# A change to a kernel

A Trainium2 kernel in raw Bass. Each change is traced through the code before it is run; then its result is given, and at the end why.

## The inputs

From the reference program:

~~~python
kernel_name = 'mk_recurrent_d2_jaxref_r8_3c6b36'
~~~

The reference program's inputs, by name, type and shape:

~~~text
L0_attn_x: float32 [4, 512, 256]
L0_attn_W_q: float32 [256, 256]
L0_attn_W_kv: float32 [256, 256]
L0_attn_W_o: float32 [256, 256]
L0_ffn_router_w: float32 [64, 256]
L0_ffn_w_gate: float32 [64, 256, 96]
L0_ffn_w_up: float32 [64, 256, 96]
L0_ffn_w_down: float32 [64, 96, 256]
L1_attn_norm_w: float32 [256]
L1_attn_wq: float32 [2048, 256]
L1_attn_wk: float32 [2048, 256]
L1_attn_wv: float32 [2048, 256]
L1_attn_wo: float32 [256, 2048]
L1_attn_qA: float32 [16, 256]
L1_attn_qB: float32 [2048, 16]
L1_attn_kA: float32 [16, 256]
L1_attn_kB: float32 [2048, 16]
L1_attn_vA: float32 [16, 256]
L1_attn_vB: float32 [2048, 16]
L1_attn_oA: float32 [16, 2048]
L1_attn_oB: float32 [256, 16]
L1_ffn_gate_w: float32 [16, 256]
L1_ffn_sgate_w: float32 [1, 256]
L1_ffn_w13: float32 [16, 352, 256]
L1_ffn_w2: float32 [16, 256, 176]
L1_ffn_shared_gate_up_w: float32 [1408, 256]
L1_ffn_shared_down_w: float32 [256, 704]
~~~

## The kernel

This version passes the check below. Parts that the changes do not touch are left out, as marked.

~~~python
from contextlib import ExitStack
import concourse.bass as bass
import numpy as np
from concourse import mybir
F32 = mybir.dt.float32
BF16 = mybir.dt.bfloat16
U32 = mybir.dt.uint32
I32 = mybir.dt.int32
ALU = mybir.AluOpType
ACT = mybir.ActivationFunctionType
AX = mybir.AxisListType
P = 128
T = 2048
NB, SEQ, D = 4, 512, 256
NT = T // P
TPB = SEQ // P
DC = D // P
# ... lines 18 to 26 left out
SCALE = DH ** -0.5
RMS_EPS = 1e-6
# ... lines 29 to 34 stand in the diff
    c = {}
    c["ident"] = np.eye(P)
    c["tri"] = (s[:, None] <= s[None, :])
    c["tri_strict"] = (s[:, None] < s[None, :])
    c["iota"] = np.tile(s[None, :], (P, 1))
    c["pid"] = s[:, None]
    c["tile_id"] = np.tile(np.arange(NT)[None, :], (P, 1))
# ... lines 42 to 48 left out
    back = f / 4 / np.sqrt(2)
# ... lines 50 to 61 left out
def build(nc, io, dbg):
    ctx = ExitStack()
    with ctx:
        def sb(name, shape, dt=F32):
            return ctx.enter_context(nc.sbuf_tensor(name, shape, dt))
        def sem(name):
            return ctx.enter_context(nc.semaphore(name))
        def dram(name, shape, dt=F32):
            return nc.dram_tensor(name, shape, dt, kind="ExternalOutput" if name in dbg else "Internal").ap()
# ... lines 71 to 76 stand in the diff
        tri = sb("tri", [P, P])
        ones = sb("ones", [P, P])
        zrow = sb("zrow", [1, 512])
        tri_bf = sb("tri_bf", [P, P], BF16)
        ones_bf = sb("ones_bf", [P, P], BF16)
        iota = sb("iota", [P, P])
        iota_bf = sb("iota_bf", [P, P], BF16)
        pid = sb("pid", [P, 1])
        tile_id = sb("tile_id", [P, NT])
        x_sb = sb("x_sb", [P, NT, D])
        s_sb = sb("s_sb", [P, NT, D])
        stat6 = sb("stat6", [P, NT, 6])
        st = sb("st", [P, 8, NT])
        rstd, nmr, rms, tmpa, tmpb, var = (st[:, k, :] for k in range(6))
# ... lines 91 to 95 left out
        wv_sb = sb("wv_sb", [P, DC, H1 * DH])
        wo_sb = sb("wo_sb", [P, H1, D])
        dest = sb("dest", [P, NT, K0], U32)
        w8 = sb("w8", [P, NT, K0])
        e8 = sb("e8", [P, NT, K0])
        pos8 = sb("pos8", [P, NT, K0])
# ... lines 102 to 108 stand in the diff
            def __init__(self):
                self.at = 0
# ... lines 111 to 125 left out
        ps = [ctx.enter_context(nc.psum_tensor(f"ps{k}", [P, 512], F32)) for k in range(8)]
# ... lines 127 to 129 left out
        def rest(eng, name):
            eng.sem_inc(turn[name], 1)
        def stage_end(eng, k):
            eng.drain().then_inc(stage, 1)
            eng.wait_ge(stage, 5 * (k + 1))
        CR = 2
        def done(eng, s, t, per=1, cr=CR):
            eng.wait_ge(s, (t + 1 + cr) * per)
        def free(eng, s, t, per=1, cr=CR):
            eng.wait_ge(s, (t + 1) * per)
        AHEAD = 4
        def upto(eng, s, k):
            eng.wait_ge(s, k + 1 + AHEAD)
        names = {}
        def loop_sem(name, by, per=1, cr=CR):
            s = sem(name)
            names.setdefault(by, []).append((s, per * cr))
            return s
        class Landed:
            def __init__(self, name, n=1, buffers=2):
                self.s = [loop_sem(f"{name}{u}", "sp", 16 * n, 1) for u in range(buffers)]
                self.n, self.buffers = n, buffers
            def done(self, eng, t, u):
                eng.wait_ge(self.s[u], 16 * self.n // self.buffers * (t - u) + 32 * self.n)
            def free(self, eng, t, u):
                eng.wait_ge(self.s[u], 16 * self.n // self.buffers * (t - u) + 16 * self.n)
# ... lines 156 to 196 left out
        yg_in = [sem(f"yg_in{u}") for u in range(2)]
        zeroed = sem("zeroed")
        mix_done = loop_sem("mix_done", "dve")
# ... lines 200 to 213 stand in the diff
        swap_rd = loop_sem("swap_rd", "act", 1, AHEAD)
        cos_rd = loop_sem("cos_rd", "dve", 1, AHEAD)
        sin_done = loop_sem("sin_done", "pool", 1, AHEAD)
        rope_done = loop_sem("rope_done", "dve", 1, AHEAD)
        v_ps = loop_sem("v_ps", "pe", 1, AHEAD)
        v_rd = loop_sem("v_rd", "act", 1, AHEAD)
        sc_ps = loop_sem("sc_ps", "pe", 1, AHEAD)
        sm_done = loop_sem("sm_done", "dve", 1, AHEAD)
        pe_done = loop_sem("pe_done", "act", 1, AHEAD)
        pn_done = loop_sem("pn_done", "pool", 1, AHEAD)
        rs_done = loop_sem("rs_done", "dve", 1, AHEAD)
        pt_ps = loop_sem("pt_ps", "pe", 1, AHEAD)
        pt_rd = loop_sem("pt_rd", "dve", 1, AHEAD)
        ot_ps = loop_sem("ot_ps", "pe", 1, AHEAD)
        ot_rd = loop_sem("ot_rd", "dve", 1, AHEAD)
# ... lines 229 to 242 stand in the diff
        RW = Region()
        w0_raw = RW.take(P, 3, DC, D)
        fwd = RW.take(P, DC, D)
        back = RW.take(P, DC, D)
# ... lines 247 to 295 left out
        R5 = Region()
        xn2 = R5.take(P, 2, D)
        hh2 = R5.take(P, 2, D)
        tr5 = R5.take(P, 2, 2, DC, P)
# ... lines 300 to 312 stand in the diff
        mask0 = R6.take(P, KW)
        mask1 = R6.take(P, KW)
        wqk = [R6.take(P, 2, DC, 512) for _ in range(2)]
# ... lines 316 to 327 left out
        oT = [R6.take(P, GH, SEQ) for _ in range(2)]
        R7 = Region()
# ... lines 330 to 341 stand in the diff
            with eng.Fori(0, NPAIR - 1) as i:
                body(i, False)
            body(NPAIR - 1, True)
        def flat(a):
            return a.rearrange("p a b -> p (a b)")
        def row(a):
            return a.rearrange("p a b -> p (a b)")
# ... lines 349 to 362 stand in the diff
        def _(sp):
            credit(sp, "sp")
            for t, name in ((ident, "ident"), (tri, "tri"), (iota, "iota"), (pid, "pid"), (tile_id, "tile_id")):
                sp.dma_start(t[:, :], io[name]).then_inc(consts_in, 16)
            for k, name in enumerate(("wq0", "wkv0", "wo0T")):
                sp.dma_start(w0_raw[:, k], io[name].rearrange("(c p) n -> p c n", p=P)).then_inc(w0_in, 16)
            sp.dma_start(fwd, io["fwd"].rearrange("(c p) n -> p c n", p=P)).then_inc(w0_in, 16)
# ... lines 370 to 374 left out
            for j, (wn, an, bn) in enumerate((("wqT", "qA", "qBT"), ("wkT", "kA", "kBT"), ("wvT", "vA", "vBT"))):
                dst = wqk_raw[:, j] if j < 2 else wv_sb[:, :, :]
# ... lines 377 to 410 left out
            stage_end(sp, 3)
            stage_end(sp, 4)
# ... lines 413 to 422 stand in the diff
                sp.dma_start(dst, io[name]).then_inc(tabs_in, 16)
# ... lines 424 to 428 left out
            with sp.Fori(1, NPAIR) as i:
                for gg in range(2):
                    upto(sp, proj_mm, 2 * GH * (2 * i + gg - 1) - 1)
                    load_group(2 * i + gg, 2 * (i % 2) + gg, i // 2, gg)
            stage_end(sp, 6)
# ... lines 434 to 452 stand in the diff
        def _(pe):
# ... lines 454 to 485 left out
            def front(t, u):
                done(pe, xn_ready, t)
                free(pe, xnT_rd, t)
                for c in range(DC):
                    last = pe.transpose(ps[u][:, c * P:(c + 1) * P], xn[:, u, c * P:(c + 1) * P], ident[:, :])
                last.then_inc(xnT_ps, 1)
                done(pe, xnT_rd, t)
                free(pe, pos_rd, t)
                for c in range(DC):
                    pe.matmul(ps[4 + u][:, 0:E0], xnT[:, u, c], rtT[:, c, :], start=(c == 0), stop=(c == DC - 1))
                for c in range(DC):
                    last = pe.matmul(ps[2 + u][:, :], xnT[:, u, c], wqkv0[:, c, :], start=(c == 0), stop=(c == DC - 1))
                last.then_inc(qkv_ps, 1)
            def back_(t, u):
                done(pe, ohe_ready, t)
                done(pe, lg_rd, t)
                for k in range(K0):
                    pe.matmul(ps[4 + u][:, E0:2 * E0], tri_bf[:, :], ohe[:, u, k], start=(k == 0), stop=(k == K0 - 1))
                for k in range(K0):
                    last = pe.matmul(ps[4 + u][:, 2 * E0:3 * E0], ones_bf[:, :], ohe[:, u, k], start=(k == 0), stop=(k == K0 - 1))
                last.then_inc(pos_ps, 1)
                done(pe, oh_ready, t)
                for k in range(K0):
                    last = pe.matmul(ps[6][:, 0:2 * PAIRS], ohlo[:, u, k], tab_rhs[:, u, k], start=False, stop=False,
                                     skip_group_check=True)
                last.then_inc(tab_mm, 1)
# ... lines 512 to 564 left out
            def front5(t, u):
                done(pe, xn2_ready, t)
                free(pe, tr5_rd, t)
                for k, a in ((0, hh2), (1, xn2)):
# ... lines 569 to 582 stand in the diff
                    upto(pe, swap_rd, 2 * h + s - 2)
# ... lines 584 to 656 left out
                        output(n, 2 * (i % 2) + gg, gg, 0 if last_pair and gg else 1)
# ... lines 658 to 693 stand in the diff
            for n in range(24):
# ... lines 695 to 697 left out
                nc.scalar.activation(a, a, ACT.Copy, scale=norm_w[:, m:m + 1]).then_inc(lora_scaled, 1)
# ... lines 699 to 701 left out
            def front(t, u):
                free(act, xnT_ps, t)
                xn_stored.free(act, t, u)
                nc.scalar.activation(xn[:, u], row(x_sb[:, bass.ds(t, 1), :]), ACT.Identity,
                                     bias=nmr[:, bass.ds(t, 1)], scale=rstd[:, bass.ds(t, 1)]).then_inc(xn_ready, 1)
                done(act, xnT_ps, t)
                free(act, qkv_ps, t)
                nc.scalar.activation(flat(xnT[:, u]), ps[u][:, 0:D], ACT.Copy).then_inc(xnT_rd, 1)
                done(act, qkv_ps, t)
                free(act, exp_done, t)
                free(act, oh_ready, t)
                nc.scalar.activation(lg[:, u], ps[4 + u][:, 0:E0], ACT.Copy).then_inc(lg_rd, 1)
                nc.scalar.activation(row(qkv[:, bass.ds(t, 1), :]), ps[2 + u][:, :], ACT.Copy).then_inc(qkv_rd, 1)
            def back_(t, u):
                done(act, top_ready, t)
                nc.scalar.activation(junk[:, u], lg[:, u], ACT.Exp, bias=negm[:, u], accum_out=zsum[:, bass.ds(t, 1)])
                nc.scalar.activation(row(e8[:, bass.ds(t, 1), :]), mx[:, u], ACT.Exp, bias=negm[:, u]).then_inc(exp_done, 1)
# ... lines 719 to 741 left out
            with act.Fori(0, NT // 2) as i:
                for u in range(2):
# ... lines 744 to 746 left out
                    nc.scalar.activation(g0[:, u], mix[:, u], ACT.Silu).then_inc(g_ready, 1)
            act.wait_ge(var_ready, 2)
            nc.scalar.activation(tmpa, var, ACT.Sqrt).then_inc(std_ready, 1)
# ... lines 750 to 774 stand in the diff
                    k = 2 * h + s
                    upto(act, cos_rd, k)
                    upto(act, rope_done, k - 2)
                    nc.scalar.activation(qk_s[0:64, s], ps[s][64:P, :], ACT.Copy)
                    nc.scalar.activation(qk_s[64:P, s], ps[s][0:64, :], ACT.Copy).then_inc(swap_rd, 1)
# ... lines 780 to 795 left out
            def pair(i, last_pair):
                for k in range(2 * GH):
# ... lines 798 to 802 left out
                    if not (last_pair and gg):
# ... lines 804 to 834 stand in the diff
                nc.vector.tensor_copy(wo0[:, m, :], ps[2 + m][:, 0:D])
            dve.wait_ge(lora_in, 16 * 13)
            for n in range(24):
# ... lines 838 to 840 left out
                nc.vector.scalar_tensor_tensor(a, ps[4 + n % 4][:, :], 1.0 / RANK, a, ALU.mult, ALU.add).then_inc(lora_add, 1)
# ... lines 842 to 989 left out
            nc.vector.tensor_scalar(tmpb, tmpb, RMS_EPS, None, ALU.add)
            dve.drain().then_inc(var_ready, 1)
# ... lines 992 to 1021 stand in the diff
                nc.vector.memset(pp[u][:, :, 0:P - WIN], 0.0)
            dve.wait_ge(tabs_in, 64)
            def cosine(h, s):
                upto(dve, proj_mm, 2 * h + s)
                upto(dve, rope_done, 2 * h + s - 2)
                nc.vector.tensor_tensor(qk_c[:, s], ps[s][:, :], cos, ALU.mult).then_inc(cos_rd, 1)
            def turned(h, u, s):
                upto(dve, sin_done, 2 * h + s)
                upto(dve, sc_ps, h - 2)
                dst = qr[:, u] if s == 0 else kr[:, u, WIN:WIN + SEQ]
# ... lines 1032 to 1057 left out
            def pair(i, last_pair):
                for k in range(2 * GH):
# ... lines 1060 to 1076 left out
                    if hh == GH - 1:
                        for half in range(2):
                            upto(dve, op_ps, 2 * n + half)
                            a = s_sb[:, bass.ds(i // 2 * TPB + 2 * half, 2), :]
                            nc.vector.tensor_tensor(a, ps[2 if half == 0 else 7][:, :].rearrange("p (a d) -> p a d", a=2), a, ALU.add)\
                                .then_inc(op_rd, 1)
# ... lines 1083 to 1104 stand in the diff
            stage_end(pool, 0)
            with pool.Fori(0, NT // 2) as i:
# ... lines 1107 to 1167 left out
            def pair(i, last_pair):
                for k in range(2 * GH):
# ... lines 1170 to 1172 left out
                    if not (last_pair and k >= 2 * GH - 2):
# ... lines 1174 to 1179 stand in the diff
    from concourse.bass_utils import run_bass_kernel_spmd
    a = {k: np.ascontiguousarray(v) for k, v in inputs.items()}
    E, I2, I = E1, 2 * F1, F1
    gu = a["L1_ffn_shared_gate_up_w"]
    shared = gu.reshape(2, NS, F1, D).transpose(1, 0, 2, 3).reshape(NS, 2 * F1, D)
    w13 = np.concatenate([a["L1_ffn_w13"], shared], 0)
# ... lines 1186 to 1200 left out
    io = {k: nc.dram_tensor(f"in_{k}", v.shape, F32, kind="ExternalInput").ap() for k, v in laid.items()}
# ... lines 1202 to 1205 left out
~~~

## The check

Each version is built for the chip and then run in the instruction-level simulator with its race detector on. The run must end, and the outputs must be finite and agree with the reference within bounds. A version can fail by a data race, a semaphore race, a deadlock, NaN or inf, wrong values, a read of memory that it has not written, or a refusal by the build. The simulator fills memory that was never written with NaN and refuses most reads of bytes that still belong to an earlier tile.

## Change 1, to the kernel above

~~~diff
--- before.py
+++ after.py
@@ -29,6 +29,8 @@
 E1, K1, F1, FS = 16, 4, 176, 704
 NS = FS // F1
 EA = E1 + NS
+XT = T * K1 // P + E1
+XSLOTS = XT * P
 KW = P + WIN
 def constants():
     s = np.arange(P)
@@ -71,6 +73,8 @@
         xn_d = dram("xn_d", (T, D))
         y0_d = dram("y0_d", (SLOTS, D))
         wqk_d = dram("wqk_d", (NG, P, 2, DC, 512))
+        xn2_d = dram("xn2_d", (T, D))
+        y1_d = dram("y1_d", (XSLOTS, D))
         hT_d = dram("hT_d", (NT, P, DC, P))
         xT_d = dram("xT_d", (NT, P, DC, P))
         ident = sb("ident", [P, P])
@@ -102,7 +106,11 @@
         zsum = sb("zsum", [P, NT])
         rz = sb("rz", [P, NT])
         idx0 = sb("idx0", [P, PAIRS], U32)
-        coef = sb("coef", [P, NT, EA])
+        dest1 = sb("dest1", [P, NT, K1], U32)
+        w4 = sb("w4", [P, NT, K1])
+        gate1 = sb("gate1", [P, NT])
+        idx1 = sb("idx1", [P, XT], U32)
+        etab = sb("etab", [1, XT], I32)
         ARENA = 98 * 256
         arena = sb("arena", [P, ARENA])
         class Region:
@@ -200,14 +208,15 @@
         g_ready = loop_sem("g_ready", "act")
         x1_done = loop_sem("x1_done", "dve")
         xn2_ready = loop_sem("xn2_ready", "act")
+        xn2_kept = loop_sem("xn2_kept", "dve")
+        xn2_out = Landed("xn2_out")
         tr5_ps = loop_sem("tr5_ps", "pe")
         tr5_rd = loop_sem("tr5_rd", "act")
         tr5_out = Landed("tr5_out", 2)
         lg5_ps = loop_sem("lg5_ps", "pe")
-        lg5_rd = loop_sem("lg5_rd", "act")
-        top5_ready = loop_sem("top5_ready", "dve")
-        exp5_done = loop_sem("exp5_done", "act")
-        rt5_done = loop_sem("rt5_done", "dve")
+        lg5_rd = loop_sem("lg5_rd", "dve")
+        chosen, counted, ranked, exp5_in, exp5_done, table_in, table_mm = (
+            sem(n) for n in ("chosen", "counted", "ranked", "exp5_in", "exp5_done", "table_in", "table_mm"))
         tabs_in = sem("tabs_in")
         h_in = Landed("h_in", 2)
         proj_mm = loop_sem("proj_mm", "pe", 1, AHEAD)
@@ -229,14 +238,29 @@
         op_ps = loop_sem("op_ps", "pe", 1, AHEAD)
         op_rd = loop_sem("op_rd", "dve", 1, AHEAD)
         w13_in = sem("w13_in")
-        xT_in = Landed("xT_in")
-        gu1_ps = loop_sem("gu1_ps", "pe")
-        sg1_ready = loop_sem("sg1_ready", "act")
-        h1_ready = loop_sem("h1_ready", "dve")
-        h1T_ps = loop_sem("h1T_ps", "pe")
-        h1T_rd = loop_sem("h1T_rd", "act")
-        dn_mm = loop_sem("dn_mm", "pe")
-        y1_ps = loop_sem("y1_ps", "pe", 1, 1)
+        ic7_ready = loop_sem("ic7_ready", "pool", 1, AHEAD)
+        xs_in = [sem(f"xs_in{u}") for u in range(4)]
+        xsT_ps = loop_sem("xsT_ps", "pe", 1, AHEAD)
+        xsT_rd = loop_sem("xsT_rd", "act", 1, AHEAD)
+        gu1_ps = loop_sem("gu1_ps", "pe", 1, AHEAD)
+        sg1_ready = loop_sem("sg1_ready", "act", 1, AHEAD)
+        h1_ready = loop_sem("h1_ready", "dve", 1, AHEAD)
+        h1T_ps = loop_sem("h1T_ps", "pe", 1, AHEAD)
+        h1T_rd = loop_sem("h1T_rd", "act", 1, AHEAD)
+        y1_ps = loop_sem("y1_ps", "pe", 1, AHEAD)
+        y1_rd = loop_sem("y1_rd", "dve", 1, AHEAD)
+        y1_out = Landed("y1_out", 1, 4)
+        xT_in = Landed("xT_in", 1, 4)
+        xT_used = loop_sem("xT_used", "pe", 1, AHEAD)
+        gus_ps = loop_sem("gus_ps", "pe", 1, AHEAD)
+        sgs_ready = loop_sem("sgs_ready", "act", 1, AHEAD)
+        hs_ready = loop_sem("hs_ready", "dve", 1, AHEAD)
+        hsT_ps = loop_sem("hsT_ps", "pe", 1, AHEAD)
+        hsT_rd = loop_sem("hsT_rd", "act", 1, AHEAD)
+        ys_ps = loop_sem("ys_ps", "pe", 1, AHEAD)
+        ic8_ready = loop_sem("ic8_ready", "pool")
+        yr_in = [sem(f"yr_in{u}") for u in range(2)]
+        sum_done = loop_sem("sum_done", "dve")
         g1_ready = loop_sem("g1_ready", "act")
         fin_ready = loop_sem("fin_ready", "dve")
         out_done = Landed("out_done")
@@ -300,13 +324,30 @@
         lg5 = R5.take(P, 2, E1 + 1)
         mx5 = R5.take(P, 2, 8)
         mi5 = R5.take(P, 2, 8, dt=U32)
-        idf5 = R5.take(P, 2, 8)
-        negm5 = R5.take(P, 2, 1)
-        ex5 = R5.take(P, 2, E1)
-        z5 = R5.take(P, 2, 2)
-        oh5 = R5.take(P, K1, E1)
-        mk5 = R5.take(P, E1)
-        sc5 = R5.take(P, 2, 2)
+        lgA = R5.take(P, NT, E1 + 1)
+        mxA = R5.take(P, NT, K1)
+        idA = R5.take(P, NT, K1)
+        exA = R5.take(P, NT, E1)
+        zA = R5.take(P, NT)
+        sgA = R5.take(P, NT)
+        ohA = R5.take(P, NT, K1, E1, dt=BF16)
+        mkA = R5.take(P, NT, E1, dt=BF16)
+        cnt = [R5.take(P, NT, E1) for _ in range(3)]
+        rank = R5.take(P, NT, E1)
+        ntl_i = R5.take(P, E1, dt=I32)
+        ntl = [R5.take(P, E1) for _ in range(3)]
+        prodA = R5.take(P, NT, K1, E1)
+        dstA = R5.take(P, NT * K1)
+        tileA = R5.take(P, NT * K1)
+        dstI = R5.take(P, NT * K1, dt=I32)
+        loA = R5.take(P, NT * K1, dt=I32)
+        hiA = R5.take(P, NT * K1, dt=I32)
+        ohloA = R5.take(P, NT * K1, P, dt=BF16)
+        ohhiA = R5.take(P, NT * K1, XT, dt=BF16)
+        tab5 = R5.take(P, NT * K1, 2 * XT, dt=BF16)
+        tab5f = R5.take(P, XT)
+        etmp = R5.take(1, XT, E1)
+        etf = R5.take(1, XT)
         R6 = Region()
         cos = R6.take(P, SEQ)
         sin = R6.take(P, SEQ)
@@ -330,12 +371,21 @@
         w13 = R7.take(P, DC, EA, 2 * F1)
         w2a = R7.take(P, EA, D)
         w2b = R7.take(F1 - P, EA, D)
-        xT = sb("xT", [P, 2, DC, P])
+        wv_flat = wv_sb[:, :, :].rearrange("p c n -> p (c n)")
+        wo_flat = wo_sb[:, :, :].rearrange("p h n -> p (h n)")
+        xs = wv_flat[:, 0:4 * D].rearrange("p (u d) -> p u d", u=4)
+        y1s = wv_flat[:, 4 * D:8 * D].rearrange("p (u d) -> p u d", u=4)
+        yr = wv_flat[:, 8 * D:16 * D].rearrange("p (u k d) -> p u k d", u=2, k=K1)
+        xsT = wo_flat[:, 0:4 * D].rearrange("p (u c n) -> p u c n", u=4, c=DC)
+        mix1 = wo_flat[:, 4 * D:6 * D].rearrange("p (u d) -> p u d", u=2)
+        h1T = wo_flat[:, 8 * D:10 * D].rearrange("p (u n) -> p u n", u=2)
+        g1 = wo_flat[:, 10 * D:12 * D].rearrange("p (u d) -> p u d", u=2)
+        fin = wo_flat[:, 6 * D:8 * D].rearrange("p (u d) -> p u d", u=2)
+        xT = wo_flat[:, 12 * D:16 * D].rearrange("p (u c n) -> p u c n", u=4, c=DC)
+        ic7 = sb("ic7", [P, 4], U32)
+        ic8 = sb("ic8", [P, 2, K1], U32)
         sg1 = sb("sg1", [P, 2, F1])
         h1 = sb("h1", [P, 2, F1])
-        h1T = sb("h1T", [P, 2, 2 * P])
-        g1 = sb("g1", [P, 2, D])
-        fin = sb("fin", [P, 2, D])
         block = ctx.enter_context(nc.Block())
         NPAIR = NB * NG // 2
         def by_pairs(eng, body):
@@ -349,14 +399,14 @@
         def credit(eng, name):
             for s, n in names.get(name, []):
                 eng.sem_inc(s, n)
-        def pipelined(front, back, eng):
+        def pipelined(front, back, eng, front_last=None):
             front(0, 0)
             with eng.Fori(0, NT // 2 - 1) as i:
                 front(2 * i + 1, 1)
                 back(2 * i, 0)
                 front(2 * i + 2, 0)
                 back(2 * i + 1, 1)
-            front(NT - 1, 1)
+            (front_last or front)(NT - 1, 1)
             back(NT - 2, 0)
             back(NT - 1, 1)
         @block.sync
@@ -413,10 +463,13 @@
             with sp.Fori(0, NT // 2) as i:
                 for u in range(2):
                     t = 2 * i + u
+                    done(sp, xn2_ready, t)
+                    sp.dma_start(xn2_d[bass.ds(t * P, P), :], xn2[:, u]).then_inc(xn2_out.s[u], 16)
                     done(sp, tr5_rd, t)
                     sp.dma_start(hT_d[bass.ds(t, 1)].rearrange("a p c n -> p (a c) n"), tr5[:, u, 0]).then_inc(tr5_out.s[u], 16)
                     sp.dma_start(xT_d[bass.ds(t, 1)].rearrange("a p c n -> p (a c) n"), tr5[:, u, 1]).then_inc(tr5_out.s[u], 16)
             for u in range(2):
+                xn2_out.done(sp, NT - 2 + u, u)
                 tr5_out.done(sp, NT - 2 + u, u)
             stage_end(sp, 5)
             for dst, name in ((cos, "cos"), (sin, "sin"), (mask0, "mask_first"), (mask1, "mask")):
@@ -434,19 +487,30 @@
             sp.dma_start(w13, io["w13T"].rearrange("(c p) e f -> p c e f", p=P)).then_inc(w13_in, 16)
             sp.dma_start(w2a, io["w2T"][:, 0:P, :].rearrange("e f d -> f e d")).then_inc(w13_in, 16)
             sp.dma_start(w2b, io["w2T"][:, P:F1, :].rearrange("e f d -> f e d")).then_inc(w13_in, 16)
-            for u in range(2):
-                sp.dma_start(xT[:, u], xT_d[u]).then_inc(xT_in.s[u], 16)
-            with sp.Fori(0, NT // 2 - 1) as i:
-                for u in range(2):
-                    t = 2 * i + u
-                    done(sp, y1_ps, t, 1, 1)
-                    sp.dma_start(xT[:, u], xT_d[bass.ds(t + 2, 1)].rearrange("a p c n -> p (a c) n")).then_inc(xT_in.s[u], 16)
-                    done(sp, fin_ready, t)
-                    sp.dma_start(io["out"][bass.ds(t * P, P), :], fin[:, u]).then_inc(out_done.s[u], 16)
-            for u in range(2):
-                t = NT - 2 + u
+            with sp.Fori(0, XT // 4) as i:
+                for u in range(4):
+                    j = 4 * i + u
+                    upto(sp, y1_rd, j)
+                    sp.dma_start(y1_d[bass.ds(j * P, P), :], y1s[:, u]).then_inc(y1_out.s[u], 16)
+            for u in range(4):
+                y1_out.done(sp, XT - 4 + u, u)
+            stage_end(sp, 7)
+            def load_xT(t, u):
+                upto(sp, xT_used, t - 4)
+                sp.dma_start(xT[:, u], xT_d[bass.ds(t, 1)].rearrange("a p c n -> p (a c) n")).then_inc(xT_in.s[u], 16)
+            def store_out(t, u):
                 done(sp, fin_ready, t)
-                sp.dma_start(io["out"][t * P:(t + 1) * P, :], fin[:, u]).then_inc(out_done.s[u], 16)
+                sp.dma_start(io["out"][bass.ds(t * P, P), :], fin[:, u]).then_inc(out_done.s[u], 16)
+            for t in range(3):
+                load_xT(t, t)
+            with sp.Fori(0, NT // 4 - 1) as i:
+                for k in range(4):
+                    load_xT(4 * i + k + 3, (k + 3) % 4)
+                    store_out(4 * i + k, k % 2)
+            for k in range(4):
+                if k == 0:
+                    load_xT(NT - 1, 3)
+                store_out(NT - 4 + k, k % 2)
             for u in range(2):
                 out_done.done(sp, NT - 2 + u, u)
         @block.tensor
@@ -569,14 +633,20 @@
                     for c in range(DC):
                         last = pe.transpose(ps[u][:, (2 * k + c) * P:(2 * k + c + 1) * P], a[:, u, c * P:(c + 1) * P], ident[:, :])
                 last.then_inc(tr5_ps, 1)
+            def back5(t, u):
                 done(pe, tr5_rd, t)
                 free(pe, lg5_rd, t)
                 for c in range(DC):
                     last = pe.matmul(ps[2 + u][:, 0:E1 + 1], tr5[:, u, 1, c], gtT[:, c, :], start=(c == 0), stop=(c == DC - 1))
                 last.then_inc(lg5_ps, 1)
-            with pe.Fori(0, NT // 2) as i:
-                for u in range(2):
-                    front5(2 * i + u, u)
+            pipelined(front5, back5, pe)
+            pe.wait_ge(chosen, 1)
+            pe.matmul(ps[4][:, 0:NT * E1], tri_bf[:, :], flat(mkA), start=True, stop=True)
+            pe.matmul(ps[5][:, 0:NT * E1], ones_bf[:, :], flat(mkA), start=True, stop=True).then_inc(counted, 1)
+            pe.wait_ge(table_in, 1)
+            for n in range(NT * K1):
+                last = pe.matmul(ps[6][:, 0:2 * XT], ohloA[:, n], tab5[:, n], start=(n == 0), stop=(n == NT * K1 - 1))
+            last.then_inc(table_mm, 1)
             stage_end(pe, 5)
             def project(h, gg, hh):
                 for s in range(2):
@@ -658,36 +728,80 @@
             by_pairs(pe, pair)
             stage_end(pe, 6)
             pe.wait_ge(w13_in, 48)
-            with pe.Fori(0, NT // 2) as i:
-                for u in range(2):
-                    t = 2 * i + u
+            def expert_of(j):
+                return pe.value_load(etab[0:1, bass.ds(j, 1)], min_val=0, max_val=E1 - 1)
+            def rows_in(i, j, u):
+                pe.wait_ge(xs_in[u], 16 * (i + 1))
+                upto(pe, xsT_rd, j - 2)
+                for c in range(DC):
+                    last = pe.transpose(ps[u % 2][:, c * P:(c + 1) * P], xs[:, u, c * P:(c + 1) * P], ident[:, :])
+                last.then_inc(xsT_ps, 1)
+            def up_proj(e, lhs, bank):
+                for c in range(DC):
+                    last = pe.matmul(ps[bank][:, 0:2 * F1], lhs[:, c], w13[:, c, bass.ds(e, 1), :].rearrange("p a f -> p (a f)"),
+                                     start=(c == 0), stop=(c == DC - 1))
+                return last
+            def turn_h(u):
+                pe.transpose(ps[4 + u][:, 0:P], h1[:, u, 0:P], ident[:, :])
+                return pe.transpose(ps[4 + u][0:F1 - P, P:2 * P], h1[:, u, P:F1], ident[:, :])
+            def down_proj(e, u, bank, start, stop):
+                pe.matmul(ps[bank][:, 0:D], h1T[:, u, 0:P], w2a[:, bass.ds(e, 1), :].rearrange("p a d -> p (a d)"),
+                          start=start, stop=False)
+                return pe.matmul(ps[bank][:, 0:D], h1T[0:F1 - P, u, P:2 * P],
+                                 w2b[:, bass.ds(e, 1), :].rearrange("p a d -> p (a d)"), start=False, stop=stop)
+            def routed_up(j, u):
+                e = expert_of(j)
+                upto(pe, xsT_rd, j)
+                upto(pe, h1_ready, j - 2)
+                up_proj(e, xsT[:, u], 2 + u % 2).then_inc(gu1_ps, 1)
+            def routed(i, k, last_tiles):
+                j = 4 * i + k
+                if not (last_tiles and k >= 2):
+                    rows_in(i + (k + 2) // 4, j + 2, (k + 2) % 4)
+                upto(pe, h1_ready, j)
+                upto(pe, h1T_rd, j - 2)
+                turn_h(k % 2).then_inc(h1T_ps, 1)
+                if not (last_tiles and k == 3):
+                    routed_up(j + 1, (k + 1) % 4)
+                e = expert_of(j)
+                upto(pe, h1T_rd, j)
+                upto(pe, y1_rd, j - 2)
+                down_proj(e, k % 2, 6 + k % 2, True, True).then_inc(y1_ps, 1)
+            rows_in(0, 0, 0)
+            rows_in(0, 1, 1)
+            routed_up(0, 0)
+            with pe.Fori(0, XT // 4 - 1) as i:
+                for k in range(4):
+                    routed(i, k, False)
+            for k in range(4):
+                routed(XT // 4 - 1, k, True)
+            stage_end(pe, 7)
+            def shared_up(t, q, u):
+                n = NS * t + q
+                if q == 0:
                     xT_in.done(pe, t, u)
-                    free(pe, fin_ready, t)
-                    pe.matmul(ps[6 + u][:, 0:D], zrow[:, 0:P], zrow[:, 0:D], start=True, stop=False, skip_group_check=True)
-                    with pe.Fori(0, EA // 2) as j:
-                        n = t * EA + 2 * j
-                        for v in range(2):
-                            e = 2 * j + v
-                            free(pe, h1_ready, n + v)
-                            for c in range(DC):
-                                last = pe.matmul(ps[v][:, 0:2 * F1], xT[:, u, c, :], w13[:, c, bass.ds(e, 1), :].rearrange("p a f -> p (a f)"),
-                                                 start=(c == 0), stop=(c == DC - 1))
-                            last.then_inc(gu1_ps, 1)
-                        for v in range(2):
-                            done(pe, h1_ready, n + v)
-                            free(pe, h1T_rd, n + v)
-                            pe.transpose(ps[2 + v][:, 0:P], h1[:, v, 0:P], ident[:, :])
-                            pe.transpose(ps[2 + v][0:F1 - P, P:2 * P], h1[:, v, P:F1], ident[:, :]).then_inc(h1T_ps, 1)
-                        for v in range(2):
-                            e = 2 * j + v
-                            done(pe, h1T_rd, n + v)
-                            pe.matmul(ps[6 + u][:, 0:D], h1T[:, v, 0:P], w2a[:, bass.ds(e, 1), :].rearrange("p a d -> p (a d)"),
-                                      start=False, stop=False, skip_group_check=True)
-                            pe.matmul(ps[6 + u][:, 0:D], h1T[0:F1 - P, v, P:2 * P],
-                                      w2b[:, bass.ds(e, 1), :].rearrange("p a d -> p (a d)"),
-                                      start=False, stop=False, skip_group_check=True).then_inc(dn_mm, 1)
-                    pe.matmul(ps[6 + u][:, 0:D], zrow[:, 0:P], zrow[:, 0:D], start=False, stop=True,
-                              skip_group_check=True).then_inc(y1_ps, 1)
+                upto(pe, hs_ready, n - 2)
+                up_proj(E1 + q, xT[:, u], 2 + q % 2).then_inc(gus_ps, 1)
+            def shared(t, u, last_tile):
+                for q in range(NS):
+                    n = NS * t + q
+                    if not (last_tile and q == NS - 1):
+                        shared_up(t + (q + 1) // NS, (q + 1) % NS, (u + (q + 1) // NS) % 4)
+                    upto(pe, hs_ready, n)
+                    upto(pe, hsT_rd, n - 2)
+                    turn_h(q % 2).then_inc(hsT_ps, 1)
+                    if q == NS - 1:
+                        pe.sem_inc(xT_used, 1)
+                    if q == 0:
+                        free(pe, sum_done, t)
+                    upto(pe, hsT_rd, n)
+                    down_proj(E1 + q, q % 2, 6 + u % 2, q == 0, q == NS - 1).then_inc(ys_ps, 1)
+            shared_up(0, 0, 0)
+            with pe.Fori(0, NT // 4 - 1) as i:
+                for k in range(4):
+                    shared(4 * i + k, k, False)
+            for k in range(4):
+                shared(NT - 4 + k, k, k == 3)
         @block.scalar
         def _(act):
             credit(act, "act")
@@ -750,25 +864,25 @@
             act.wait_ge(var_ready, 3)
             nc.scalar.activation(tmpb, tmpb, ACT.Sqrt).then_inc(std_ready, 1)
             stage_end(act, 4)
-            with act.Fori(0, NT // 2) as i:
-                for u in range(2):
-                    t = 2 * i + u
-                    free(act, tr5_ps, t)
-                    nc.scalar.activation(xn2[:, u], row(x_sb[:, bass.ds(t, 1), :]), ACT.Identity,
-                                         bias=nmr[:, bass.ds(t, 1)], scale=rstd[:, bass.ds(t, 1)])
-                    act.drain()
-                    nc.scalar.activation(hh2[:, u], xn2[:, u], ACT.Copy, scale=rms[:, bass.ds(t, 1)])
-                    nc.scalar.activation(row(s_sb[:, bass.ds(t, 1), :]), xn2[:, u], ACT.Copy).then_inc(xn2_ready, 1)
-                    done(act, tr5_ps, t)
-                    tr5_out.free(act, t, u)
-                    free(act, lg5_ps, t)
-                    nc.scalar.activation(tr5[:, u].rearrange("p a b c -> p (a b c)"), ps[u][:, :], ACT.Copy).then_inc(tr5_rd, 1)
-                    done(act, lg5_ps, t)
-                    free(act, rt5_done, t)
-                    nc.scalar.activation(lg5[:, u], ps[2 + u][:, 0:E1 + 1], ACT.Copy).then_inc(lg5_rd, 1)
-                    done(act, top5_ready, t)
-                    nc.scalar.activation(ex5[:, u], lg5[:, u, 0:E1], ACT.Exp, bias=negm5[:, u], accum_out=z5[:, u, 0:1])
-                    nc.scalar.activation(z5[:, u, 1:2], lg5[:, u, E1:E1 + 1], ACT.Exp, scale=-1.0).then_inc(exp5_done, 1)
+            def front(t, u):
+                free(act, tr5_ps, t)
+                free(act, xn2_kept, t)
+                xn2_out.free(act, t, u)
+                nc.scalar.activation(xn2[:, u], row(x_sb[:, bass.ds(t, 1), :]), ACT.Identity,
+                                     bias=nmr[:, bass.ds(t, 1)], scale=rstd[:, bass.ds(t, 1)])
+                act.drain()
+                nc.scalar.activation(hh2[:, u], xn2[:, u], ACT.Copy, scale=rms[:, bass.ds(t, 1)]).then_inc(xn2_ready, 1)
+            def back_(t, u):
+                done(act, tr5_ps, t)
+                tr5_out.free(act, t, u)
+                free(act, lg5_ps, t)
+                nc.scalar.activation(tr5[:, u].rearrange("p a b c -> p (a b c)"), ps[u][:, :], ACT.Copy).then_inc(tr5_rd, 1)
+            pipelined(front, back_, act)
+            act.wait_ge(exp5_in, 1)
+            nc.scalar.activation(flat(exA), flat(exA), ACT.Exp)
+            nc.scalar.activation(flat(w4[:, :, :]), flat(w4[:, :, :]), ACT.Exp)
+            nc.scalar.activation(sgA, lgA[:, :, E1], ACT.Exp, scale=-1.0)
+            act.drain().then_inc(exp5_done, 1)
             stage_end(act, 5)
             def swap(h):
                 for s in range(2):
@@ -804,31 +918,56 @@
                         value_out(n + 1, 1 - gg, hh)
             by_pairs(act, pair)
             stage_end(act, 6)
-            with act.Fori(0, NT // 2) as i:
-                for u in range(2):
-                    t = 2 * i + u
-                    with act.Fori(0, EA // 2) as j:
-                        n = t * EA + 2 * j
-                        for v in range(2):
-                            done(act, gu1_ps, n + v)
-                            free(act, h1_ready, n + v)
-                            nc.scalar.activation(sg1[:, v], ps[v][:, 0:F1], ACT.Silu).then_inc(sg1_ready, 1)
-                        for v in range(2):
-                            done(act, h1T_ps, n + v)
-                            free(act, dn_mm, n + v)
-                            nc.scalar.activation(h1T[:, v, 0:P], ps[2 + v][:, 0:P], ACT.Copy)
-                            nc.scalar.activation(h1T[0:F1 - P, v, P:2 * P], ps[2 + v][0:F1 - P, P:2 * P], ACT.Copy)
-                            act.drain().then_inc(h1T_rd, 1)
-                    done(act, y1_ps, t, 1, 1)
-                    free(act, fin_ready, t)
-                    nc.scalar.activation(g1[:, u], ps[6 + u][:, 0:D], ACT.Silu).then_inc(g1_ready, 1)
+            def evacuate(dst, src):
+                nc.scalar.activation(dst, src, ACT.Copy)
+            def rows_out(j, u):
+                upto(act, xsT_ps, j)
+                upto(act, gu1_ps, j - 4)
+                nc.scalar.activation(flat(xsT[:, u]), ps[u % 2][:, 0:D], ACT.Copy).then_inc(xsT_rd, 1)
+            def gate_out(s_in, s_free, s_out, j, u):
+                upto(act, s_in, j)
+                upto(act, s_free, j - 2)
+                nc.scalar.activation(sg1[:, u], ps[2 + u][:, 0:F1], ACT.Silu).then_inc(s_out, 1)
+            def h_out(s_in, s_free, s_out, j, u):
+                upto(act, s_in, j)
+                upto(act, s_free, j - 2)
+                nc.scalar.activation(h1T[:, u, 0:P], ps[4 + u][:, 0:P], ACT.Copy)
+                nc.scalar.activation(h1T[0:F1 - P, u, P:2 * P], ps[4 + u][0:F1 - P, P:2 * P], ACT.Copy)
+                act.drain().then_inc(s_out, 1)
+            def routed(i, k, last_tiles):
+                j = 4 * i + k
+                if not (last_tiles and k >= 2):
+                    rows_out(j + 2, (k + 2) % 4)
+                h_out(h1T_ps, y1_ps, h1T_rd, j, k % 2)
+                if not (last_tiles and k == 3):
+                    gate_out(gu1_ps, h1_ready, sg1_ready, j + 1, (k + 1) % 2)
+            rows_out(0, 0)
+            rows_out(1, 1)
+            gate_out(gu1_ps, h1_ready, sg1_ready, 0, 0)
+            with act.Fori(0, XT // 4 - 1) as i:
+                for k in range(4):
+                    routed(i, k, False)
+            for k in range(4):
+                routed(XT // 4 - 1, k, True)
+            stage_end(act, 7)
+            def shared(t, u, last_tile=False):
+                for q in range(NS):
+                    n = NS * t + q
+                    if not (last_tile and q == NS - 1):
+                        gate_out(gus_ps, hs_ready, sgs_ready, n + 1, (q + 1) % 2)
+                    h_out(hsT_ps, ys_ps, hsT_rd, n, q % 2)
+            def out_gate(t, u):
+                done(act, sum_done, t)
+                free(act, fin_ready, t)
+                nc.scalar.activation(g1[:, u], mix1[:, u], ACT.Silu).then_inc(g1_ready, 1)
+            gate_out(gus_ps, hs_ready, sgs_ready, 0, 0)
+            pipelined(shared, out_gate, act, lambda t, u: shared(t, u, True))
         @block.vector
         def _(dve):
             credit(dve, "dve")
             nc.vector.memset(ones[:, :], 1.0).then_inc(setup, 1)
             nc.vector.memset(zrow[:, :], 0.0).then_inc(setup, 1)
             nc.vector.memset(ones_bf[:, :], 1.0).then_inc(setup, 1)
-            nc.vector.memset(coef[:, :, :], 0.0)
             dve.wait_ge(w0_mm, 1)
             for m in range(DC):
                 nc.vector.tensor_copy(wqkv0[:, m, :], ps[m][:, :])
@@ -992,30 +1131,100 @@
             dve.wait_ge(std_ready, 3)
             nc.vector.reciprocal(rms, tmpb)
             stage_end(dve, 4)
-            with dve.Fori(0, NT // 2) as i:
-                for u in range(2):
-                    t = 2 * i + u
-                    done(dve, lg5_rd, t)
-                    free(dve, exp5_done, t)
-                    rest(dve, "dve")
-                    nc.vector.max(mx5[:, u], lg5[:, u, 0:E1])
+            def front5(t, u):
+                done(dve, xn2_ready, t)
+                nc.vector.tensor_copy(row(s_sb[:, bass.ds(t, 1), :]), xn2[:, u]).then_inc(xn2_kept, 1)
+            def back5(t, u):
+                done(dve, lg5_ps, t)
+                nc.vector.tensor_copy(lg5[:, u], ps[2 + u][:, 0:E1 + 1]).then_inc(lg5_rd, 1)
+                dve.drain()
+                nc.vector.max(mx5[:, u], lg5[:, u, 0:E1])
+                nc.vector.tensor_copy(row(lgA[:, bass.ds(t, 1), :]), lg5[:, u])
+                dve.drain()
+                nc.vector.max_index(mi5[:, u], mx5[:, u], lg5[:, u, 0:E1])
+                nc.vector.tensor_copy(row(mxA[:, bass.ds(t, 1), :]), mx5[:, u, 0:K1])
+                dve.drain()
+                nc.vector.tensor_copy(row(idA[:, bass.ds(t, 1), :]), mi5[:, u, 0:K1])
+            pipelined(front5, back5, dve)
+            dve.drain()
+            nc.vector.tensor_tensor(exA, lgA[:, :, 0:E1], mxA[:, :, 0:1].to_broadcast([P, NT, E1]), ALU.subtract)
+            nc.vector.tensor_tensor(w4[:, :, :], mxA, mxA[:, :, 0:1].to_broadcast([P, NT, K1]), ALU.subtract)
+            dve.drain().then_inc(exp5_in, 1)
+            for n in range(0, NT, 4):
+                nc.vector.tensor_tensor(ohA[:, n:n + 4].rearrange("p n k e -> p (n k) e"),
+                                        iota_bf[:, 0:E1].unsqueeze(1).to_broadcast([P, 4 * K1, E1]),
+                                        flat(idA[:, n:n + 4]).unsqueeze(2).to_broadcast([P, 4 * K1, E1]), ALU.is_equal)
+            dve.drain()
+            nc.vector.tensor_tensor(mkA, ohA[:, :, 0], ohA[:, :, 1], ALU.add)
+            nc.vector.tensor_tensor(rank, ohA[:, :, 2], ohA[:, :, 3], ALU.add)
+            dve.drain()
+            nc.vector.tensor_tensor(mkA, mkA, rank, ALU.add)
+            dve.drain().then_inc(chosen, 1)
+            dve.wait_ge(counted, 1)
+            nc.vector.tensor_copy(flat(rank), ps[4][:, 0:NT * E1])
+            nc.vector.tensor_copy(flat(cnt[0]), ps[5][:, 0:NT * E1])
+            def running(a, b, n, at):
+                step = 1
+                while step < n:
                     dve.drain()
-                    nc.vector.max_index(mi5[:, u], mx5[:, u], lg5[:, u, 0:E1])
-                    nc.vector.tensor_scalar(negm5[:, u], mx5[:, u, 0:1], -1.0, None, ALU.mult).then_inc(top5_ready, 1)
-                    dve.drain()
-                    nc.vector.tensor_copy(idf5[:, u], mi5[:, u])
-                    dve.drain()
-                    nc.vector.tensor_tensor(oh5, iota[:, 0:E1].unsqueeze(1).to_broadcast([P, K1, E1]),
-                                            idf5[:, u, 0:K1].unsqueeze(2).to_broadcast([P, K1, E1]), ALU.is_equal)
-                    dve.drain()
-                    nc.vector.tensor_reduce(mk5, oh5.rearrange("p k e -> p e k"), AX.X, ALU.add)
-                    done(dve, exp5_done, t)
-                    nc.vector.tensor_scalar(z5[:, u, 1:2], z5[:, u, 1:2], 1.0, None, ALU.add)
-                    dve.drain()
-                    nc.vector.reciprocal(sc5[:, u], z5[:, u])
-                    dve.drain()
-                    nc.vector.scalar_tensor_tensor(row(coef[:, bass.ds(t, 1), 0:E1]), ex5[:, u], sc5[:, u, 0:1], mk5, ALU.mult, ALU.mult)
-                    nc.vector.tensor_scalar(row(coef[:, bass.ds(t, 1), E1:EA]), ones[:, 0:NS], sc5[:, u, 1:2], None, ALU.mult).then_inc(rt5_done, 1)
+                    nc.vector.tensor_tensor(at(b, step, n), at(a, step, n), at(a, 0, n - step), ALU.add)
+                    nc.vector.tensor_copy(at(b, 0, step), at(a, 0, step))
+                    a, b, step = b, a, 2 * step
+                dve.drain()
+                return a
+            nc.vector.tensor_copy(flat(cnt[2]), ps[5][:, 0:NT * E1])
+            upto_tile = running(cnt[2], cnt[1], NT, lambda a, lo, hi: a[:, lo:hi])
+            nc.vector.tensor_scalar(ntl_i, upto_tile[:, NT - 1], float(P - 1), None, ALU.add)
+            dve.drain()
+            nc.vector.tensor_scalar(ntl_i, ntl_i, 7, None, ALU.arith_shift_right)
+            dve.drain()
+            nc.vector.tensor_copy(ntl[0], ntl_i)
+            nc.vector.tensor_copy(ntl[2], ntl_i)
+            upto_expert = running(ntl[2], ntl[1], E1, lambda a, lo, hi: a[:, lo:hi])
+            nc.vector.tensor_tensor(ntl[0], upto_expert, ntl[0], ALU.subtract)
+            nc.vector.tensor_tensor(rank, rank, upto_tile, ALU.add)
+            nc.vector.tensor_tensor(etmp, iota[0:1, 0:XT].unsqueeze(2).to_broadcast([1, XT, E1]),
+                                    upto_expert[0:1].unsqueeze(1).to_broadcast([1, XT, E1]), ALU.is_ge)
+            dve.drain()
+            nc.vector.tensor_reduce(etf, etmp, AX.X, ALU.add)
+            nc.vector.tensor_tensor(rank, rank, cnt[0], ALU.subtract)
+            nc.vector.tensor_scalar(ntl[0], ntl[0], float(P), None, ALU.mult)
+            dve.drain()
+            nc.vector.tensor_scalar(etab[:, :], etf, float(E1 - 1), None, ALU.min)
+            nc.vector.tensor_tensor(rank, rank, ntl[0].unsqueeze(1).to_broadcast([P, NT, E1]), ALU.add)
+            dve.drain()
+            for k in range(K1):
+                nc.vector.tensor_tensor(prodA[:, :, k], ohA[:, :, k], rank, ALU.mult)
+            dve.drain()
+            nc.vector.tensor_reduce(dstA, prodA.rearrange("p n k e -> p (n k) e"), AX.X, ALU.add)
+            dve.drain()
+            nc.vector.tensor_copy(flat(dest1[:, :, :]), dstA)
+            nc.vector.tensor_copy(dstI, dstA)
+            nc.vector.tensor_copy(tileA.rearrange("p (n k) -> p n k", k=K1), tile_id[:, :].unsqueeze(2).to_broadcast([P, NT, K1]))
+            dve.drain()
+            nc.vector.tensor_scalar(loA, dstI, P - 1, None, ALU.bitwise_and)
+            nc.vector.tensor_scalar(hiA, dstI, 7, None, ALU.arith_shift_right)
+            dve.drain()
+            nc.vector.tensor_tensor(ohloA, iota_bf[:, :].unsqueeze(1).to_broadcast([P, NT * K1, P]),
+                                    loA.unsqueeze(2).to_broadcast([P, NT * K1, P]), ALU.is_equal)
+            nc.vector.tensor_tensor(ohhiA, iota_bf[:, 0:XT].unsqueeze(1).to_broadcast([P, NT * K1, XT]),
+                                    hiA.unsqueeze(2).to_broadcast([P, NT * K1, XT]), ALU.is_equal)
+            dve.drain()
+            nc.vector.tensor_scalar(tab5[:, :, 0:XT], ohhiA, pid[:, 0:1], None, ALU.mult)
+            nc.vector.tensor_tensor(tab5[:, :, XT:2 * XT], ohhiA, tileA.unsqueeze(2).to_broadcast([P, NT * K1, XT]), ALU.mult)
+            dve.drain().then_inc(table_in, 1)
+            dve.wait_ge(exp5_done, 1)
+            nc.vector.tensor_reduce(zA, exA, AX.X, ALU.add)
+            nc.vector.tensor_scalar(sgA, sgA, 1.0, None, ALU.add)
+            dve.drain()
+            nc.vector.reciprocal(zA, zA)
+            nc.vector.reciprocal(gate1[:, :], sgA)
+            dve.drain()
+            nc.vector.tensor_tensor(w4[:, :, :], w4[:, :, :], zA.unsqueeze(2).to_broadcast([P, NT, K1]), ALU.mult)
+            dve.wait_ge(table_mm, 1)
+            nc.vector.tensor_copy(tab5f, ps[6][:, 0:XT])
+            dve.drain()
+            nc.vector.scalar_tensor_tensor(idx1[:, :], ps[6][:, XT:2 * XT], float(P), tab5f, ALU.mult, ALU.add)
             stage_end(dve, 5)
             nc.vector.memset(kr[:, :, 0:WIN], 0.0)
             for u in range(2):
@@ -1083,22 +1292,46 @@
                             dve.drain()
             by_pairs(dve, pair)
             stage_end(dve, 6)
-            with dve.Fori(0, NT // 2) as i:
-                for u in range(2):
-                    t = 2 * i + u
-                    with dve.Fori(0, EA // 2) as j:
-                        n = t * EA + 2 * j
-                        for v in range(2):
-                            done(dve, sg1_ready, n + v)
-                            free(dve, h1T_ps, n + v)
-                            nc.vector.scalar_tensor_tensor(h1[:, v], sg1[:, v],
-                                                           coef[:, bass.ds(t, 1), bass.ds(2 * j + v, 1)].rearrange("p a b -> p (a b)"),
-                                                           ps[v][:, F1:2 * F1], ALU.mult, ALU.mult).then_inc(h1_ready, 1)
-                    done(dve, g1_ready, t)
-                    out_done.free(dve, t, u)
-                    nc.vector.tensor_tensor(g1[:, u], g1[:, u], row(s_sb[:, bass.ds(t, 1), :]), ALU.mult)
+            def product(s_in, s_free, s_out, j, u):
+                upto(dve, s_in, j)
+                upto(dve, s_free, j - 2)
+                nc.vector.tensor_tensor(h1[:, u], sg1[:, u], ps[2 + u][:, F1:2 * F1], ALU.mult).then_inc(s_out, 1)
+            def routed(i, k, last_tiles):
+                j = 4 * i + k
+                if not (last_tiles and k == 3):
+                    product(sg1_ready, h1T_ps, h1_ready, j + 1, (k + 1) % 2)
+                upto(dve, y1_ps, j)
+                y1_out.free(dve, j, k)
+                nc.vector.tensor_copy(y1s[:, k], ps[6 + k % 2][:, 0:D]).then_inc(y1_rd, 1)
+            product(sg1_ready, h1T_ps, h1_ready, 0, 0)
+            with dve.Fori(0, XT // 4 - 1) as i:
+                for k in range(4):
+                    routed(i, k, False)
+            for k in range(4):
+                routed(XT // 4 - 1, k, True)
+            stage_end(dve, 7)
+            def shared(t, u, last_tile=False):
+                for q in range(NS):
+                    if not (last_tile and q == NS - 1):
+                        product(sgs_ready, hsT_ps, hs_ready, NS * t + q + 1, (q + 1) % 2)
+            def sum_up(t, u):
+                upto(dve, ys_ps, NS * t + NS - 1)
+                dve.wait_ge(yr_in[u], 16 * K1 // 2 * (t - u) + 16 * K1)
+                free(dve, g1_ready, t)
+                nc.vector.tensor_scalar(mix1[:, u], ps[6 + u][:, 0:D], gate1[:, bass.ds(t, 1)], None, ALU.mult)
+                for k in range(K1):
                     dve.drain()
-                    nc.vector.tensor_tensor(fin[:, u], row(x_sb[:, bass.ds(t, 1), :]), g1[:, u], ALU.add).then_inc(fin_ready, 1)
+                    last = nc.vector.scalar_tensor_tensor(mix1[:, u], yr[:, u, k],
+                                                          w4[:, bass.ds(t, 1), k:k + 1].rearrange("p a b -> p (a b)"), mix1[:, u],
+                                                          ALU.mult, ALU.add)
+                last.then_inc(sum_done, 1)
+                done(dve, g1_ready, t)
+                out_done.free(dve, t, u)
+                nc.vector.tensor_tensor(g1[:, u], g1[:, u], row(s_sb[:, bass.ds(t, 1), :]), ALU.mult)
+                dve.drain()
+                nc.vector.tensor_tensor(fin[:, u], row(x_sb[:, bass.ds(t, 1), :]), g1[:, u], ALU.add).then_inc(fin_ready, 1)
+            product(sgs_ready, hsT_ps, hs_ready, 0, 0)
+            pipelined(shared, sum_up, dve, lambda t, u: shared(t, u, True))
         @block.gpsimd
         def _(pool):
             credit(pool, "pool")
@@ -1174,6 +1407,26 @@
                         sine(h + 2)
             by_pairs(pool, pair)
             stage_end(pool, 6)
+            with pool.Fori(0, XT // 4) as i:
+                for u in range(4):
+                    j = 4 * i + u
+                    upto(pool, xsT_ps, j - 4)
+                    rest(pool, "pool")
+                    nc.gpsimd.tensor_copy(ic7[:, u:u + 1], idx1[:, bass.ds(j, 1)]).then_inc(ic7_ready, 1)
+                    upto(pool, ic7_ready, j)
+                    rest(pool, "pool")
+                    pool.indirect_dma_start(xs[:, u], None, xn2_d, bass.IndirectOffsetOnAxis(ap=ic7[:, u:u + 1], axis=0)).then_inc(xs_in[u], 16)
+            stage_end(pool, 7)
+            with pool.Fori(0, NT // 2) as i:
+                for u in range(2):
+                    t = 2 * i + u
+                    free(pool, sum_done, t)
+                    rest(pool, "pool")
+                    nc.gpsimd.tensor_copy(ic8[:, u], row(dest1[:, bass.ds(t, 1), :])).then_inc(ic8_ready, 1)
+                    done(pool, ic8_ready, t)
+                    rest(pool, "pool")
+                    for k in range(K1):
+                        pool.indirect_dma_start(yr[:, u, k], None, y1_d, bass.IndirectOffsetOnAxis(ap=ic8[:, u, k:k + 1], axis=0)).then_inc(yr_in[u], 16)
 DEBUG = ()
 def kernel(**inputs):
     import concourse.bacc as bacc
~~~

### Trace

1. Hunks in order.
 - Constants: XT = 2048*4/128 + 16 = 80, XSLOTS = 10240.
 - DRAM xn2_d, y1_d; SBUF dest1, w4, gate1, idx1, etab replace coef.
 - Semaphores: xn2_kept, xn2_out, one-shot stage-5 sems, stage-7 and stage-8 loop sems; lg5_rd moves to dve.
 - R5: lgA through etf. Stage-7/8 buffers become views of wv_sb and wo_sb; ic7, ic8 are new.
 - pipelined gains front_last.
 - SP: stores xn2, then y1 tiles, then a fourfold xT ring.
 - PE, ACT, DVE: stage 5 pipelined plus a routing table; stage 7 routed tiles with a run-time expert; stage 8 shared experts and the sum.
 - Pool: gathers xs (stage 7) and yr (stage 8).

2. Space. R5 in 4-byte words: xn2, hh2, tr5 make 2048; lg5, mx5, mi5 66; lgA to sgA 688; ohA, mkA 640; cnt, rank 1024; ntl 64; prodA 1024; five 64s 320; ohloA 4096; ohhiA 2560; tab5 5120; tab5f, etmp, etf 1440. The sum is 19090 of 25088. Outside the arena, coef, xT, h1T, g1 and fin leave (over 9 KiB) and under 1.5 KiB arrives.

3. Views. DH, H1 are in left-out lines. The 64-row rope halves, 512-wide groups and `i // 2 * TPB` give DH = 128, NG = 4, H1 = 16, so wv_sb and wo_sb each hold 4096 = 16*D words. wo_flat ranges 0-4, 4-6, 6-8, 8-10, 10-12, 12-16 are disjoint; wv_flat 0-4, 4-8, 8-16 too. Do stage-6 reads of the weights overlap the first writes? Pool's gather and ACT's rows_out follow `stage_end(..., 6)`, which waits on all five drains; the xT loads follow stage 7. Ordered.

4. Besides ACT itself, which makes hh2 from it, xn2 slot u has readers PE, DVE and SP. ACT's front(2) waits `free(act, tr5_ps, t)`, `free(act, xn2_kept, t)` and `xn2_out.free`: counts 3, 3, and 16*1//2*2+16 = 32, each meaning tile 0 finished after the credits. hh2 has only PE. tr5 is guarded by tr5_out.free and `free(act, lg5_ps, t)`; ps[2+u] by lg5_rd, now incremented by DVE's copy. The order front0, front1, back0, front2, back1 is the same on PE, ACT and DVE; SP issues xn2(1) after tr5_rd(0), and ACT's front(3) needs it only after back(0). No cycle. The removed rt5_done, top5_ready waits have no remaining partner.

5. Routing on DVE. The Trainium skill's VectorE page says the pipeline drain does not make a same-engine read-after-write safe, so each dependent pair here needs a wait or an explicit `dve.drain()`. `rank + upto_tile - cnt[0]` gives earlier tiles plus the in-tile rank, with drains between. ntl[0] becomes prefix minus own, times 128.

6. Is the in-tile rank zero-based? It needs tri_bf strict. constants() has both tri and tri_strict, only tri goes into the fp32 tile, and the line filling tri_bf is left out. A separate strict table suggests the bf16 tile takes it; the printed lines do not settle it.

7. Table. etab[j] counts experts whose inclusive tile prefix is at most j, the right expert, capped at 15 for unused tiles. At most 64+16 = 80 tiles are needed. The 64 matmuls accumulate into ps[6][:, 0:160], started at n = 0. `idx1 = ps[6] tile * 128 + tab5f` takes one PSUM tensor input. Values at most 127 are exact in bf16. Empty slots give index 0, a written row of xn2_d.

8. Weights. exA and w4 have the row maximum subtracted; DVE's drain raises exp5_in, ACT's drain raises exp5_done, and DVE touches neither between. w4 = exp(top - max)/Z and gate1 = 1/(1+exp(-x)) equal the removed coef.

9. Stage 7 banks. rows_in uses ps[j%2] with xsT_rd(j-2). Up uses ps[2+j%2] with h1_ready(j-2), which implies sg1 was read. turn_h uses ps[4+j%2] with h1T_rd(j-2). Down uses ps[6+j%2] with y1_rd(j-2). ACT and DVE share bank 2+u, but product waits sg1_ready(j), so no collision. SBUF slots: xs by xsT_ps(j-4), xsT by gu1_ps(j-4), sg1 by h1_ready(j-2), h1 by h1T_ps(j-2), h1T by y1_ps(j-2), y1s by y1_out.free (4*4i+16).

10. Stage 7 order. PE: rows 0, rows 1, up 0, rows 2, turn 0, up 1, down 0. ACT: out 0, out 1, gate 0, out 2, h_out 0, gate 1. DVE: product 0, product 1, y1 copy 0. Product 1 needs gate 1, which needs only up 1 and h_out 0; down 0 does not wait for it. At j = 40: rows_in(42) with i+0, slot 2, waits 16*11 on xs_in[2], the eleventh gather. At j = 78 and 79 rows stop and at 79 up stops; 80 tiles match on every engine. The pool's ic7 slot is rewritten only after xsT_ps(j-4), past that gather.

11. etab is read by PE's value_load after stage 5's barrier, on partition 0; the register indexes w13 and w2 within 0..15. Register allocation is the builder's.

12. Does xT_used signal too early? `pe.sem_inc` is a sequencer instruction, and the PSUM page says such an increment does not show earlier matmuls complete. At q = 3, however, PE has passed `upto(pe, hs_ready, n)` with n = 4t+3; that came from product, behind gate_out, behind gus_ps(4t+3), carried by the last up matmul reading tile t. Matmuls complete in order, so the reads are over. Closed by that wait.

13. Stage 8 order. DVE does products 1-4, 5-8, then sum_up(0). Product 8 needs up(2,0), made at the end of PE's shared(1), which needs no sum. PE blocks first in shared(2) on sum_done(0); DVE reaches sum_up(0) before it. ACT's out_gate(0) also comes after shared(1). SP loads 0-3, stores 0, loads 4 after xT_used(0); up(4,0) lies in shared(3). Last load is 15, slot 3. xT_in at t=4 wants 4*4+32 = 48: credit plus two loads.

14. Sum. Bank 6+t%2 is begun at q == 0 after sum_done(t-2) and closed at q == 3. yr_in: four gathers add 64 per tile, waited as 64, then 128; the slot reopens after sum_done(t-2), so no other increments can meet it. y1_d is fully written: 80 stores, waited by `y1_out.done` before stage_end 7. mix1 is guarded by g1_ready, g1 by fin_ready, fin by out_done; each in-place step has a drain.

15. Forecast. No fault follows from the printed lines. The riskiest access is SP's reload of xT under xT_used, closed by `upto(pe, hs_ready, n)` ahead of the increment. What remains open is the left-out fill of tri_bf and the builder's handling of run-time expert indices. A pass is expected.

Verdict before the run: it passes the check (chance of passing: 77 in 100).

### Result

The version passed the check.

## Why change 1 passed

A near version failed with a data race:

~~~text
RaceCondition: Single-core race (core 0)
READ(arena) without proper synchronization with prior op WRITE(arena) which is DVE instruction #870, but this READ is only synchronized with DVE instructions through #868.
Prior Instruction I-5122 : DVE TensorCopy out=[dt.float32@arena_set+3442:[[25088, 128], [1, 256]]] in=[dt.float32@ps5_set:[[512, 128], [1, 256]]] 
Current Instruction I-5123 : DVE TensorCopy out=[dt.float32@arena_set+3954:[[25088, 128], [1, 256]]] in=[dt.float32@arena_set+3442:[[25088, 128], [1, 256]]] 
~~~

From that version to this one:

~~~diff
--- before.py
+++ after.py
@@ -1173,5 +1173,5 @@
                 dve.drain()
                 return a
-            nc.vector.tensor_copy(cnt[2], cnt[0])
+            nc.vector.tensor_copy(flat(cnt[2]), ps[5][:, 0:NT * E1])
             upto_tile = running(cnt[2], cnt[1], NT, lambda a, lo, hi: a[:, lo:hi])
             nc.vector.tensor_scalar(ntl_i, upto_tile[:, NT - 1], float(P - 1), None, ALU.add)
~~~

The near version broke at the point where the counts get a second copy. `running` overwrites its buffers, while `cnt[0]` must survive for `nc.vector.tensor_tensor(rank, rank, cnt[0], ALU.subtract)`. `cnt[2]` is therefore a separate seed.

Here the seed is `nc.vector.tensor_copy(flat(cnt[2]), ps[5][:, 0:NT * E1])`. It reads PSUM bank 5, already ordered by `dve.wait_ge(counted, 1)`, and needs nothing from the copy into `cnt[0]` just before it. `running` then opens with `dve.drain()`, so the first addition finds `cnt[2]` complete.

The near version used `nc.vector.tensor_copy(cnt[2], cnt[0])`, with no drain or wait after the write of `cnt[0]`. Its message names that pair: I-5122 writes arena+3442 from ps5 and I-5123 reads arena+3442 and writes arena+3954. The R5 sizes before `cnt` sum to 3442 words, and 3954 is 512 on: two 256-word buffers, `cnt[0]` to `cnt[2]`.

The deciding rule: queue order on VectorE does not make a read after a write safe without a semaphore wait or an explicit drain; the VectorE page, too, says that the engine's own DRAIN does not make one safe. The message reports the missing synchronization. What a chip would return here is not shown: the stale `tensor_copy` that the page measured read only the tail of a tile, while this one reads all 256 words from the start.

The trace in hindsight. Step 5 decided it: it states the same-engine rule and follows the drains through `running`. It is incomplete on the critical line, though: it never asks where `cnt[2]` gets its data, so the PSUM source that avoids the race goes unmentioned. Step 15 names the xT reload as riskiest; that access is closed, but the near version broke at the `cnt[2]` seed.

Step 2's sizes recount to 19090 words, and its first four groups end at 3442, as the message shows for `cnt[0]`. Step 3 infers DH and H1 and step 6 guesses the contents of `tri_bf`, both from left-out lines; the pass settles the `tri_bf` doubt and the run-time expert indices for the simulator.

To carry over. When a change adds a chain of VectorE instructions, list the source of every copy, including those just before a helper that drains, and check that a drain or a semaphore wait lies between it and the VectorE write it reads.
